# A change to a kernel

A Trainium2 kernel in raw Bass. Each change is traced through the code before it is run; then its result is given, and at the end why.

## The inputs

From the reference program:

~~~python
kernel_name = 'mk_xattn_ffn_d1_seqx_r4_1ec210'
~~~

The reference program's inputs, by name, type and shape:

~~~text
x: float32 [4, 512, 512]
ctx_512: float32 [4, 1601, 128]
L0_xattn_Wq: float32 [2048, 512]
L0_xattn_w_kc_q: float32 [16, 128, 384]
L0_xattn_w_kc_kv: float32 [16, 128, 128]
L0_xattn_W_qr: float32 [16, 384, 64]
L0_xattn_W_kr: float32 [16, 128, 64]
L0_xattn_Wo: float32 [512, 2048]
L0_ffn_router_w: float32 [512, 8]
L0_ffn_router_b: float32 [8]
L0_ffn_expert_w: float32 [8, 512, 512]
L0_ffn_expert_b: float32 [8, 512]
L0_ffn_proj_w: float32 [512, 512]
L0_ffn_proj_b: float32 [512]
L0_ffn_norm_w: float32 [512]
~~~

## The kernel

This version passes the check below. Parts that the changes do not touch are left out, as marked.

~~~python
from contextlib import ExitStack
import numpy as np
import concourse.bass as bass
from concourse import mybir
F32 = mybir.dt.float32
F32R = mybir.dt.float32r
U32 = mybir.dt.uint32
ACT = mybir.ActivationFunctionType
ALU = mybir.AluOpType
AX = mybir.AxisListType
P = 128
B, S, D = 4, 512, 512
L, C = 1601, 128
H, K, CQ, R = 16, 128, 384, 64
E = 8
LT = (L + P - 1) // P
LR = L - (LT - 1) * P
ST = S // P
KD = D // P
QT = CQ // P
CH = 402
CHUNKS = [(c * CH, min(CH, L + 1 - c * CH), min(CH, L - c * CH)) for c in range(4)]
GROUPS = [range(4 * g, min(4 * g + 4, LT)) for g in range(4)]
HW = S // 2
NT = B * ST
LN_EPS, RMS_EPS = 1e-5, 1e-6
WQ = D + CQ
PF, PL = 16 * B, 8
class Place:
    def __init__(self, h, n, p):
        self.h, self.n, self.p = h, n, p
    def has(self, d):
        return self.h is None or 0 <= self.h + d < H
def heads_of(eng, b, step):
    n0 = b * H
    for h in (0, 1):
        step(Place(h, n0 + h, h % 2))
    with eng.Fori(1, H // 2 - 1) as i:
        for p in (0, 1):
            step(Place(None, n0 + i * 2 + p, p))
    for h in range(H - 2, H + 1):
        step(Place(h, n0 + h, h % 2))
def pairs(eng, step):
    for p in (0, 1):
        step(0, p, p, True)
    with eng.Fori(1, H // 2) as i:
        for p in (0, 1):
            step(i, p, i * 2 + p, False)
def build(nc, x, kv, w_first, w_fold, w_score, router_w, router_b, expert_w, expert_b, proj_w,
          proj_b, norm_w, rope_q, rope_k, iota, out):
    with ExitStack() as ctx:
        sem = lambda name: ctx.enter_context(nc.semaphore(name))
        x1_dram = nc.dram_tensor("x1_scratch", (P, NT, D), F32).ap()
        fold_g = nc.dram_tensor("g_scratch", (H, P, CQ), F32).ap()
        fold_o = nc.dram_tensor("wo_scratch", (H, P, D), F32).ap()
# ... lines 56 to 65 left out
def fold_weights(nc, mem, sem, w_fold, w_score, fold_g, fold_o, folds_stored):
    sb = lambda name, shape, dt=F32: mem.enter_context(nc.sbuf_tensor(name, shape, dt))
# ... lines 68 to 70 left out
    bank = [mem.enter_context(nc.psum_tensor(f"fold_ps{i}", [P, 512], F32)) for i in range(4)]
    loaded, made_g, made_o = [sem("fold_loaded0"), sem("fold_loaded1")], sem("made_g"), sem("made_o")
    copied_g, copied_o = sem("copied_g"), sem("copied_o")
    with nc.Block() as block:
        @block.sync
        def _(sp):
            def step(i, p, n, first):
                if p == 0 and not first:
                    sp.wait_ge(made_o, i * 2)
                sp.dma_start(fold_in[p][:], w_fold[bass.ds(n, 1)].rearrange("a p n -> (a p) n")).then_inc(loaded[p], 16)
                sp.dma_start(score_in[p][:], w_score[bass.ds(n, 1)].rearrange("a p n -> (a p) n")).then_inc(loaded[p], 16)
            pairs(sp, step)
        @block.tensor
        def _(pe):
            def step(i, p, n, first):
                pe.wait_ge(loaded[p], i * 32 + 32)
                if p == 0 and not first:
                    pe.wait_ge(copied_g, i * 2)
                    pe.wait_ge(copied_o, i * 2)
                for m in range(QT):
                    mm = nc.tensor.matmul(bank[2 * p][:, m * P:(m + 1) * P], score_in[p][:, m * P:(m + 1) * P],
                                          score_in[p][:, CQ:CQ + C], start=True, stop=True)
                mm.then_inc(made_g, 1)
                nc.tensor.matmul(bank[2 * p + 1][:], fold_in[p][:, 0:C], fold_in[p][:, C:C + D],
                                 start=True, stop=True).then_inc(made_o, 1)
            pairs(pe, step)
        @block.vector
        def _(dve):
            def step(i, p, n, first):
                dve.wait_ge(made_g, n + 1)
                if p == 0 and not first:
                    dve.wait_ge(folds_stored, i * 64)
                nc.vector.tensor_copy(fold_out[p][:, 0:CQ], bank[2 * p][:, 0:CQ]).then_inc(copied_g, 1)
            pairs(dve, step)
        @block.scalar
        def _(act):
            def step(i, p, n, first):
                act.wait_ge(made_o, n + 1)
                if p == 0 and not first:
                    act.wait_ge(folds_stored, i * 64)
                nc.scalar.activation(fold_out[p][:, CQ:CQ + D], bank[2 * p + 1][:], ACT.Copy).then_inc(copied_o, 1)
                act.wait_ge(copied_o, n + 1)
                act.wait_ge(copied_g, n + 1)
                act.dma_start(fold_g[bass.ds(n, 1)].rearrange("a p n -> (a p) n"), fold_out[p][:, 0:CQ]).then_inc(folds_stored, 16)
                act.dma_start(fold_o[bass.ds(n, 1)].rearrange("a p n -> (a p) n"), fold_out[p][:, CQ:CQ + D]).then_inc(folds_stored, 16)
            pairs(act, step)
def attention(nc, mem, sem, x, kv, w_first, fold_g, fold_o, rope_q, rope_k, folds_stored, x1_dram,
              x1_stored):
    sb = lambda name, shape, dt=F32: mem.enter_context(nc.sbuf_tensor(name, shape, dt))
# ... lines 120 to 124 left out
    wo = pair("wo", [P, D])
    qk = pair("qk", [P, S])
    qr = pair("qr", [P, QT, S])
    qc = [pair(f"qc{p}", [P, S]) for p in (0, 1)]
    ctxT = pair("ctxT", [P, S])
# ... lines 130 to 134 left out
    wo_in = sb("wo_in", [P, D])
# ... lines 136 to 150 left out
    with ExitStack() as shared:
        sh = lambda name, shape: shared.enter_context(nc.sbuf_tensor(name, shape, F32))
# ... lines 153 to 155 left out
    psum = lambda name, shape: mem.enter_context(nc.psum_tensor(name, shape, F32))
    score_bank = psum("score_bank", [P, 4, 512])
    turn_bank = [psum(f"turn_bank{i}", [P, 4, P]) for i in (0, 1)]
    ctx_bank = psum("ctx_bank", [P, S])
    item_bank = psum("item_bank", [P, 512])
    tables_in, kv_loaded, krope_in, x_in = sem("tables_in"), sem("kv_loaded"), sem("krope_in"), sem("x_in")
    wq_loaded, wo_loaded = sem("wq_loaded"), sem("wo_loaded")
# ... lines 163 to 167 left out
    wq_hi, wq_lo, wo_hi, wo_lo = sem("wq_hi"), sem("wq_lo"), sem("wo_hi"), sem("wo_lo")
    scores_ready, max_part, nmax_ready = sem("scores_ready"), sem("max_part"), sem("nmax_ready")
    exp_done, sum_done, recip_done = sem("exp_done"), sem("sum_done"), sem("recip_done")
    e_turned, e_hi, e_lo = sem("e_turned"), sem("e_hi"), sem("e_lo")
    pv_done, ctx_hi, ctx_lo = sem("pv_done"), sem("ctx_hi"), sem("ctx_lo")
    qa_ready, qa_hi, qa_lo = sem("qa_ready"), sem("qa_hi"), sem("qa_lo")
# ... lines 174 to 176 left out
    op_ready, op_done = sem("op_ready"), sem("op_done")
    f32 = lambda ap: ap.bitcast(F32)
    with nc.Block() as block:
        @block.sync
        def _(sp):
# ... lines 182 to 185 left out
            one = lambda t, h: t[bass.ds(h, 1)].rearrange("a p n -> (a p) n")
            def load_batch(b, first):
                kv_b = kv[bass.ds(b, 1)]
                if not first:
# ... lines 190 to 192 left out
                if not first:
                    sp.wait_ge(pv_done, b * 2 * H)
                sp.dma_start(cos_k[:], rope_k[0]).then_inc(krope_in, 16)
                sp.dma_start(sin_k[:], rope_k[1]).then_inc(krope_in, 16)
                if not first:
                    sp.wait_ge(x1_stored, b * 16)
                sp.dma_start(x1[:], x[bass.ds(b, 1)].rearrange("a (t p) d -> p (a t) d", p=P)).then_inc(x_in, 16)
                def load_first(h, free):
                    if free is not None:
                        sp.wait_ge(wq_lo, free)
                    sp.dma_start(wq_in[:, 0:WQ], one(w_first, h)).then_inc(wq_loaded, 16)
                    sp.dma_start(wq_in[:, WQ:WQ + CQ], one(fold_g, h)).then_inc(wq_loaded, 16)
                def load_out(h, free):
                    if free is not None:
                        sp.wait_ge(wo_lo, free)
                    sp.dma_start(wo_in[:], one(fold_o, h)).then_inc(wo_loaded, 16)
                load_first(0, None if first else b * H)
                load_first(1, b * H + 1)
                load_out(0, None if first else b * H)
                with sp.Fori(2, H) as h:
                    load_first(h, b * H + h)
# ... lines 214 to 219 left out
        def _(pool):
            nc.gpsimd.memset(ident[:], 0.0).then_inc(ident_zero, 1)
            nc.gpsimd.memset(kv_in[:, LT - 1, :], 0.0).then_inc(pad_ready, 1)
            pool.wait_ge(ident_zero, 1)
            nc.gpsimd.affine_select(out=ident[:], in_=ident[:], compare_op=ALU.not_equal, fill=1.0, base=0,
                                    pattern=[[-1, P]], channel_multiplier=1).then_inc(ident_ready, 1)
            def low(out, full, high):
                return nc.gpsimd.tensor_tensor(out, full, f32(high), ALU.subtract)
            def first_low(n):
                pool.wait_ge(wq_hi, n + 1)
                low(wq[1][:], wq_in[:], wq[0][:]).then_inc(wq_lo, 1)
            def rope(n, m):
                pool.wait_ge(rope_mult, n * 3 + max(2, m + 1))
                nc.gpsimd.tensor_tensor(straight[:, m, :], straight[:, m, :], turned_q[:, m, :], ALU.add).then_inc(rope_sum, 1)
            def rope_low(n, m):
                pool.wait_ge(rope_hi, n * 3 + (m + 1))
                low(qr[1][:, m, :], straight[:, m, :], qr[0][:, m, :]).then_inc(rope_lo, 1)
            def head(at):
                n = at.n
                if at.has(-1):
                    pool.wait_ge(wo_hi, n)
                    low(wo[1][:], wo_in[:], wo[0][:]).then_inc(wo_lo, 1)
                if at.has(1):
                    rope(n + 1, 0)
                    rope(n + 1, 1)
                    rope_low(n + 1, 0)
                    rope_low(n + 1, 1)
                    rope(n + 1, 2)
                    rope_low(n + 1, 2)
                if at.has(2):
                    first_low(n + 2)
            with pool.Fori(0, B) as b:
                n0 = b * H
                first_low(n0)
                for m in range(QT):
                    rope(n0, m)
                    rope_low(n0, m)
                first_low(n0 + 1)
                heads_of(pool, b, head)
        @block.tensor
        def _(pe):
            def split_product(out, w, xx, first, last):
                nc.tensor.matmul(out, w[0], xx[0], start=first, stop=False)
                nc.tensor.matmul(out, w[0], xx[1], start=False, stop=False)
                return nc.tensor.matmul(out, w[1], xx[0], start=False, stop=last)
            def chain_a(n):
                pe.wait_ge(wq_lo, n + 1)
                for k in range(KD):
                    w = [t[:, k * P:(k + 1) * P] for t in wq]
                    mm = split_product(item_bank[:], w, [t[:, k, :] for t in xnT], k == 0, k == KD - 1)
                mm.then_inc(qa_ready, 1)
            def chain_b(n, m):
                if m == 0:
                    pe.wait_ge(qa_lo, n + 1)
                else:
                    pe.wait_ge(rope_mult, n * 3 + m)
                w = [t[:, D + m * P:D + (m + 1) * P] for t in wq]
                split_product(item_bank[:], w, [t[:] for t in qk], True, True).then_inc(qb_ready, 1)
            def chain_c(n):
                pe.wait_ge(rope_mult, n * 3 + 3)
                for m in range(QT):
                    if m != 1:
                        pe.wait_ge(rope_lo, n * 3 + max(2, m + 1))
                    w = [t[:, WQ + m * P:WQ + (m + 1) * P] for t in wq]
                    mm = split_product(item_bank[:], w, [t[:, m, :] for t in qr], m == 0, m == QT - 1)
                mm.then_inc(qc_ready, 1)
            def scores(at, t, c):
                lo, width, _ = CHUNKS[c]
                if t == 0 and c == 0:
                    pe.wait_ge(qc_lo, at.n + 1)
                if t > 0 or at.h != 0:
                    pe.wait_ge(exp_done, at.n * 16 + (4 * t + c - 3))
                q = [w[:, t * P:(t + 1) * P] for w in qc[at.p]]
                split_product(score_bank[:, c, 0:width], q, [k[:, lo:lo + width] for k in kvT], True, True).then_inc(scores_ready, 1)
            def turn(n, h, t, g, added=None):
                if g == 0:
                    pe.wait_ge(exp_done, n * 16 + (4 * t + 4))
                if not (h == 0 and t == 0 and g < 2):
                    pe.wait_ge(e_lo, n * 16 + (4 * t + g - 1))
                if added is not None:
                    pe.wait_ge(op_done, added)
                for i, lt in enumerate(GROUPS[g]):
                    rows = min(P, L - lt * P)
                    mm = nc.tensor.transpose(turn_bank[g % 2][0:rows, i, :], e32[t % 2][:, lt * P:lt * P + rows], ident[:])
                mm.then_inc(e_turned, 1)
            def context(n, half, part, first=False):
                out = ctx_bank[:, half * HW:(half + 1) * HW]
                if part == 0:
                    pe.wait_ge(e_lo, n * 16 + (8 * half + 8))
                    if half == 0 and not first:
                        pe.wait_ge(ctx_lo, n)
                kp, ep = ((0, 0), (0, 1), (1, 0))[part]
                for lt in range(LT):
                    rows = min(P, L - lt * P)
                    mm = nc.tensor.matmul(out, kvl[kp][0:rows, lt, :], eT[half][ep][0:rows, lt, :],
                                          start=(part == 0 and lt == 0), stop=(part == 2 and lt == LT - 1))
                if part == 2:
                    mm.then_inc(pv_done, 1)
            def project(at, j):
                n = at.n - 1
                if j == 0:
                    pe.wait_ge(wo_lo, n + 1)
                    pe.wait_ge(ctx_lo, n + 1)
                if at.has(0):
                    pe.wait_ge(e_lo, at.n * 16 + (8 if j < 2 else 12))
                elif j >= 2:
                    pe.wait_ge(op_done, n * 4 + (j - 1))
                out = turn_bank[j % 2][:].rearrange("p k c -> p (k c)")
                split_product(out, [t[:, j * P:(j + 1) * P] for t in ctxT], [t[:] for t in wo], True, True).then_inc(op_ready, 1)
            def head(at):
                n = at.n
                for t in range(ST):
                    for c in range(4):
                        if at.has(0):
                            scores(at, t, c)
                        if t > 0 and at.has(0):
                            turn(n, at.h, t - 1, c, n * 4 + (c - 3) if t == 3 and c < 2 and at.has(-1) else None)
                        if t == 0 and at.has(-1):
                            turn(n - 1, None, ST - 1, c, n * 4 + (c - 5) if c < 2 and at.has(-2) else None)
                    if t == 0:
                        if at.has(-1):
                            context(n - 1, 0, 2)
                        if at.has(1):
                            chain_a(n + 1)
                    if t == 1:
                        if at.has(1):
                            chain_b(n + 1, 0)
                        if at.has(-1):
                            context(n - 1, 1, 0)
                        if at.has(1):
                            chain_b(n + 1, 1)
                        if at.has(-1):
                            context(n - 1, 1, 1)
                    if t == 2:
                        if at.has(-1):
                            context(n - 1, 1, 2)
                        if at.has(1):
                            chain_b(n + 1, 2)
                        if at.has(-1):
                            project(at, 0)
                            project(at, 1)
                    if t == 3:
                        if at.has(1):
                            chain_c(n + 1)
                        if at.has(0):
                            context(n, 0, 0, at.h == 0)
                        if at.has(-1):
                            project(at, 2)
                        if at.has(0):
                            context(n, 0, 1)
                        if at.has(-1):
                            project(at, 3)
            pe.wait_ge(ident_ready, 1)
            with pe.Fori(0, B) as b:
                for g in range(8):
                    if g >= 2:
                        pe.wait_ge(pro_lo, b * 8 + (g - 1))
                    if g < 4:
                        pe.wait_ge(xn_ready, b * 4 + (g + 1))
                        for k in range(KD):
                            mm = nc.tensor.transpose(turn_bank[g % 2][:, k, :], xn[g % 2][:, k * P:(k + 1) * P], ident[:])
                    else:
                        if g == 4:
                            pe.wait_ge(kv_roped, b + 1)
                        for i, lt in enumerate(GROUPS[g - 4]):
                            mm = nc.tensor.transpose(turn_bank[g % 2][:, i, :], kv_r[:, lt, :], ident[:])
                    mm.then_inc(pro_turned, 1)
                n0 = b * H
                pe.wait_ge(pro_lo, b * 8 + 8)
                chain_a(n0)
                for m in range(QT):
                    chain_b(n0, m)
                chain_c(n0)
                pe.wait_ge(kv_lo, b + 1)
                heads_of(pe, b, head)
        @block.scalar
        def _(act):
            def hi(out, in_):
                return nc.scalar.activation(out, in_, ACT.Copy)
            def chain_hi(n, m):
                act.wait_ge(rope_sum, n * 3 + (m + 1))
                hi(qr[0][:, m, :], straight[:, m, :]).then_inc(rope_hi, 1)
            def turn_hi(n, h, t, g):
                act.wait_ge(e_turned, n * 16 + (4 * t + g + 1))
                half, k = t // 2, len(GROUPS[g])
                rows = P if g < 3 else LR
                if g == 0 and t % 2 == 0 and h != 0:
                    act.wait_ge(pv_done, n * 2 + (half - 1))
                hi(eT[half][0][0:rows, 4 * g:4 * g + k, (t % 2) * P:(t % 2 + 1) * P], turn_bank[g % 2][0:rows, 0:k, :]).then_inc(e_hi, 1)
            def head(at):
                n = at.n
                for t in range(ST):
                    for g in range(4):
                        if t > 0 and at.has(0):
                            turn_hi(n, at.h, t - 1, g)
                        if t == 0 and at.has(-1):
                            turn_hi(n - 1, None, ST - 1, g)
                    if t == 2:
                        if at.has(1):
                            chain_hi(n + 1, 0)
                            chain_hi(n + 1, 1)
                        if at.has(-1):
                            act.wait_ge(pv_done, n * 2)
                            hi(ctxT[0][:], ctx_bank[:]).then_inc(ctx_hi, 1)
                    if t == 3 and at.has(1):
                        act.wait_ge(qc_ready, n + 2)
                        hi(qc[1 - at.p][0][:], item_bank[:]).then_inc(qc_hi, 1)
                    if at.has(0):
                        act.wait_ge(nmax_ready, n * 4 + (t + 1))
                        for c, (lo, _, width) in enumerate(CHUNKS):
                            nc.scalar.activation(e32[t % 2][:, lo:lo + width], score_bank[:, c, 0:width], ACT.Exp,
                                                 bias=nmax[:, at.p, t:t + 1],
                                                 accum_out=sums[:, at.p, t, c:c + 1]).then_inc(exp_done, 1)
                    if t == 0:
                        if at.has(-1):
                            act.wait_ge(wo_loaded, n * 16)
                            if at.has(-2):
                                act.wait_ge(op_ready, n * 4 - 4)
                            hi(wo[0][:], wo_in[:]).then_inc(wo_hi, 1)
                        if at.has(1):
                            act.wait_ge(qa_ready, n + 2)
                            hi(qk[0][:], item_bank[:]).then_inc(qa_hi, 1)
                    if t == 2 and at.has(1):
                        chain_hi(n + 1, 2)
                    if t == 3 and at.has(2):
                        act.wait_ge(wq_loaded, n * 32 + 96)
                        hi(wq[0][:], wq_in[:]).then_inc(wq_hi, 1)
            with act.Fori(0, B) as b:
                n0 = b * H
                act.wait_ge(eps_added, b + 1)
                nc.scalar.activation(std[:], var[:], ACT.Sqrt).then_inc(std_ready, 1)
                act.wait_ge(wq_loaded, n0 * 32 + 32)
                hi(wq[0][:], wq_in[:]).then_inc(wq_hi, 1)
                for g in range(8):
                    act.wait_ge(pro_turned, b * 8 + (g + 1))
                    if g < 4:
                        hi(xnT[0][:, :, g * P:(g + 1) * P], turn_bank[g % 2][:]).then_inc(pro_hi, 1)
                    else:
                        k = len(GROUPS[g - 4])
                        lo = GROUPS[g - 4][0] * P
                        hi(kvT[0][:, lo:lo + k * P], turn_bank[g % 2][:, 0:k, :].rearrange("p k c -> p (k c)")).then_inc(pro_hi, 1)
                hi(kvl[0][:], kv_r[:]).then_inc(kv_hi, 1)
                act.wait_ge(qa_ready, n0 + 1)
                hi(qk[0][:], item_bank[:]).then_inc(qa_hi, 1)
                for m in range(QT):
                    chain_hi(n0, m)
                act.wait_ge(qc_ready, n0 + 1)
                hi(qc[0][0][:], item_bank[:]).then_inc(qc_hi, 1)
                act.wait_ge(wq_loaded, n0 * 32 + 64)
                hi(wq[0][:], wq_in[:]).then_inc(wq_hi, 1)
                heads_of(act, b, head)
                act.wait_ge(op_done, n0 * 4 + 4 * H)
                act.dma_start(x1_dram[:, bass.ds(b * ST, ST), :], x1[:]).then_inc(x1_stored, 16)
        @block.vector
        def _(dve):
            def low(out, full, high):
                return nc.vector.tensor_tensor(out, full, f32(high), ALU.subtract)
            def chain_rope(n, m, first=False):
                dve.wait_ge(qb_ready, n * 3 + (m + 1))
                if m == 0 and not first:
                    dve.wait_ge(rope_lo, n * 3)
                nc.vector.tensor_tensor(straight[:, m, :], item_bank[:], cos_q[:, m, :], ALU.mult)
                if m < 2:
                    nc.vector.tensor_tensor(turned_q[:, 1 - m, :], item_bank[:], sin_q[:, m, :], ALU.mult).then_inc(rope_mult, 1)
                else:
                    nc.vector.tensor_tensor(turned_q[64:P, m, :], item_bank[0:64, :], sin_q[0:64, m, :], ALU.mult)
                    nc.vector.tensor_tensor(turned_q[0:64, m, :], item_bank[64:P, :], sin_q[64:P, m, :], ALU.mult).then_inc(rope_mult, 1)
            def turn_lo(n, t, g):
                dve.wait_ge(e_hi, n * 16 + (4 * t + g + 1))
                half, k = t // 2, len(GROUPS[g])
                rows = P if g < 3 else LR
                cols = slice((t % 2) * P, (t % 2 + 1) * P)
                low(eT[half][1][0:rows, 4 * g:4 * g + k, cols], turn_bank[g % 2][0:rows, 0:k, :],
                    eT[half][0][0:rows, 4 * g:4 * g + k, cols]).then_inc(e_lo, 1)
            def reciprocal(n, p, t):
                dve.wait_ge(exp_done, n * 16 + (4 * t + 4))
                nc.vector.tensor_reduce(rsum[:], sums[:, p, t, :], AX.X, ALU.add).then_inc(sum_done, 1)
                dve.wait_ge(sum_done, n * 4 + (t + 1))
                nc.vector.reciprocal(recip[:, p, t:t + 1], rsum[:]).then_inc(recip_done, 1)
            def add_output(n, p, j, first):
                dve.wait_ge(op_ready, n * 4 + (j + 1))
                if not first:
                    dve.wait_ge(op_done, n * 4 + (j - 3))
                out = turn_bank[j % 2][:].rearrange("p k c -> p (k c)")
                nc.vector.scalar_tensor_tensor(x1[:, j, :], out, recip[:, p, j:j + 1], x1[:, j, :],
                                               ALU.mult, ALU.add).then_inc(op_done, 1)
            def head(at):
                n = at.n
                for t in range(ST):
                    for c, (_, _, width) in enumerate(CHUNKS):
                        if at.has(0):
                            dve.wait_ge(scores_ready, n * 16 + (4 * t + c + 1))
                            nc.vector.tensor_reduce(mx[:, c:c + 1], score_bank[:, c, 0:width], AX.X, ALU.max).then_inc(max_part, 1)
                        if t > 0 and at.has(0):
                            turn_lo(n, t - 1, c)
                        if t == 0 and at.has(-1):
                            turn_lo(n - 1, ST - 1, c)
                    if at.has(0):
                        dve.wait_ge(max_part, n * 16 + (4 * t + 4))
                        nc.vector.tensor_reduce(nmax[:, at.p, t:t + 1], mx[:], AX.X, ALU.max, negate=True).then_inc(nmax_ready, 1)
                    if t > 0 and at.has(0):
                        reciprocal(n, at.p, t - 1)
                    if t == 0 and at.has(-1):
                        reciprocal(n - 1, 1 - at.p, ST - 1)
                    if t == 0 and at.has(1):
                        dve.wait_ge(qa_hi, n + 2)
                        low(qk[1][:], item_bank[:], qk[0][:]).then_inc(qa_lo, 1)
                    if t == 1 and at.has(1):
                        chain_rope(n + 1, 0)
                        chain_rope(n + 1, 1)
                    if t == 2:
                        if at.has(-1):
                            dve.wait_ge(ctx_hi, n)
                            low(ctxT[1][:], ctx_bank[:], ctxT[0][:]).then_inc(ctx_lo, 1)
                        if at.has(1):
                            chain_rope(n + 1, 2)
                        if at.has(-1):
                            add_output(n - 1, 1 - at.p, 0, at.h == 1)
                            add_output(n - 1, 1 - at.p, 1, at.h == 1)
                    if t == 3:
                        if at.has(1):
                            dve.wait_ge(qc_hi, n + 2)
                            low(qc[1 - at.p][1][:], item_bank[:], qc[1 - at.p][0][:]).then_inc(qc_lo, 1)
                        if at.has(-1):
                            add_output(n - 1, 1 - at.p, 2, at.h == 1)
                            add_output(n - 1, 1 - at.p, 3, at.h == 1)
            dve.wait_ge(tables_in, 32)
            with dve.Fori(0, B) as b:
                n0 = b * H
                dve.wait_ge(x_in, b * 16 + 16)
                for t in range(ST):
# ... lines 551 to 555 left out
                dve.wait_ge(var_ready, b * 4 + 4)
                nc.vector.tensor_scalar(var[:], mv[:, :, 1], LN_EPS, None, ALU.add).then_inc(eps_added, 1)
                dve.wait_ge(std_ready, b + 1)
                nc.vector.reciprocal(rstd[:], std[:]).then_inc(rstd_ready, 1)
                dve.wait_ge(rstd_ready, b + 1)
                def norm(t):
                    if t >= 2:
                        dve.wait_ge(pro_turned, b * 8 + (t - 1))
                    nc.vector.tensor_scalar(xn[t % 2][:], x1[:, t, :], mv[:, t, 0:1], rstd[:, t:t + 1],
                                            ALU.subtract, ALU.mult).then_inc(xn_ready, 1)
# ... lines 566 to 575 left out
                for g in range(8):
                    dve.wait_ge(pro_hi, b * 8 + (g + 1))
                    if g < 4:
                        low(xnT[1][:, :, g * P:(g + 1) * P], turn_bank[g % 2][:], xnT[0][:, :, g * P:(g + 1) * P]).then_inc(pro_lo, 1)
                        if g < 2:
                            norm(g + 2)
# ... lines 582 to 586 left out
                dve.wait_ge(kv_hi, b + 1)
                low(kvl[1][:], kv_r[:], kvl[0][:]).then_inc(kv_lo, 1)
                dve.wait_ge(qa_hi, n0 + 1)
                low(qk[1][:], item_bank[:], qk[0][:]).then_inc(qa_lo, 1)
                for m in range(QT):
                    chain_rope(n0, m, True)
                dve.wait_ge(qc_hi, n0 + 1)
                low(qc[0][1][:], item_bank[:], qc[0][0][:]).then_inc(qc_lo, 1)
                heads_of(dve, b, head)
def experts(nc, mem, sem, x1_dram, x1_stored, router_w, router_b, expert_w, expert_b, proj_w, proj_b,
            norm_w, iota, out):
    sb = lambda name, shape, dt=F32: mem.enter_context(nc.sbuf_tensor(name, shape, dt))
# ... lines 599 to 619 left out
    psum = lambda name, shape: mem.enter_context(nc.psum_tensor(name, shape, F32))
# ... lines 621 to 628 left out
    PIECES = E * KD // 2 + KD // 2
# ... lines 630 to 632 left out
    with nc.Block() as block:
# ... lines 634 to 646 left out
            def load_norm(n):
                sp.wait_ge(s["z_ready"], n)
                sp.dma_start(x_norm[:], x1_rows[:, bass.ds(n, 1)].rearrange("p a d -> p (a d)")).then_inc(s["xn_in"], 16)
# ... lines 650 to 659 left out
        @block.gpsimd
        def _(pool):
            nc.gpsimd.memset(ident[:], 0.0).then_inc(s["id_zero"], 1)
            pool.wait_ge(s["id_zero"], 1)
            nc.gpsimd.affine_select(out=ident[:], in_=ident[:], compare_op=ALU.not_equal, fill=1.0, base=0,
                                    pattern=[[-1, P]], channel_multiplier=1).then_inc(s["id_ready"], 1)
            pool.wait_ge(s["small_in"], 16 * (5 + E))
            x1_rows = x1_dram
            out_rows = out.rearrange("b s d -> (b s) d").rearrange("(n p) d -> p n d", p=P)
            one = lambda v, n: v[:, bass.ds(n, 1)].rearrange("p a d -> p (a d)")
            def store(n):
                pool.wait_ge(s["fin_ready"], n + 1)
                pool.wait_ge(s["res_in"], n * 16 + 16)
                nc.gpsimd.tensor_tensor(y[:], y[:], x_res[:], ALU.add).then_inc(s["out_ready"], 1)
                pool.wait_ge(s["out_ready"], n + 1)
                pool.dma_start(one(out_rows, n), y[:]).then_inc(s["out_stored"], 16)
            pool.wait_ge(s["z_ready"], 1)
            nc.gpsimd.tensor_tensor(z_res[0][:], z[:], pb[:], ALU.add).then_inc(s["res_ready"], 1)
            pool.dma_start(x_res[:], x1_rows[:, 0, :]).then_inc(s["res_in"], 16)
            pool.wait_ge(s["z_ready"], 2)
            nc.gpsimd.tensor_tensor(z_res[1][:], z[:], pb[:], ALU.add).then_inc(s["res_ready"], 1)
            with pool.Fori(0, NT // 2 - 1) as i:
                for p in (0, 1):
                    n = i * 2 + p
                    store(n)
                    pool.dma_start(x_res[:], one(x1_rows, n + 1)).then_inc(s["res_in"], 16)
                    pool.wait_ge(s["z_ready"], n + 3)
                    nc.gpsimd.tensor_tensor(z_res[p][:], z[:], pb[:], ALU.add).then_inc(s["res_ready"], 1)
            store(NT - 2)
            pool.dma_start(x_res[:], x1_rows[:, NT - 1, :]).then_inc(s["res_in"], 16)
            store(NT - 1)
            pool.wait_ge(s["out_stored"], 16 * NT)
        @block.tensor
        def _(pe):
            def split_product(out_ap, w, xx, first, last):
                nc.tensor.matmul(out_ap, w[0], xx[0], start=first, stop=False)
                nc.tensor.matmul(out_ap, w[0], xx[1], start=False, stop=False)
                return nc.tensor.matmul(out_ap, w[1], xx[0], start=False, stop=last)
            def turn(bank, src, done):
                for k in range(KD):
                    mm = nc.tensor.transpose(bank[:, k, :], src[:, k * P:(k + 1) * P], ident[:])
                mm.then_inc(done, 1)
            def over_width(bank, w, x_of, done):
                for k in range(KD):
                    mm = split_product(bank, [t[:, k, :] for t in w], x_of(k), k == 0, k == KD - 1)
                mm.then_inc(done, 1)
            def turn_z(n):
                pe.wait_ge(s["z_ready"], n + 1)
                turn(z_bank, z, s["z_turned"])
            def route(n, p):
                pe.wait_ge(s["z_lo"], n + 1)
                over_width(router_bank[:, 0:E], zT[p], lambda k: [t[:, k, :] for t in rw], s["routed"])
# ... lines 712 to 738 left out
        def _(act):
            def hi(out_ap, in_):
                return nc.scalar.activation(out_ap, in_, ACT.Copy)
            def z_root(n):
                act.wait_ge(s["z_var"], n + 1)
                nc.scalar.activation(std, var, ACT.Sqrt).then_inc(s["z_std"], 1)
            def z_high(n, p):
                act.wait_ge(s["z_turned"], n + 1)
                hi(zT[p][0][:], z_bank[:]).then_inc(s["z_hi"], 1)
            def ratio_of(n):
                act.wait_ge(s["diff_ready"], n + 1)
                nc.scalar.activation(ratio, diff, ACT.Exp).then_inc(s["ratio_ready"], 1)
            def tile(at):
                n, p = at.n, at.p
                for e in range(E):
# ... lines 754 to 756 left out
                    if e == 2 and at.has(-1):
                        act.wait_ge(s["comb_turned"], n)
                        hi(combT[0][:], comb_bank[:]).then_inc(s["comb_hi"], 1)
                    if e == 4 and at.has(1):
                        z_high(n + 1, 1 - p)
# ... lines 762 to 771 left out
            act.wait_ge(s["small_in"], 16 * (5 + E))
            hi(rw[0][:], rw_in[:]).then_inc(s["rw_hi"], 1)
            z_root(0)
            z_high(0, 0)
            z_root(1)
            ratio_of(0)
            for t in range(PIECES):
                w, r = piece(t)
                act.wait_ge(s[f"stage_in{t % 2}"], 16 * (t // 2 + 1))
                hi(w[0][:, 2 * r:2 * r + 2, :], stage[t % 2][:]).then_inc(s["w_hi"], 1)
            heads_of(act, 0, tile)
        @block.vector
        def _(dve):
            def low(out_ap, full, high):
                return nc.vector.tensor_tensor(out_ap, full, f32(high), ALU.subtract)
            def z_stats(n):
                dve.wait_ge(s["xn_in"], n * 16 + 16)
                nc.vector.bn_stats(stats, x_norm[:]).then_inc(s["z_stat"], 1)
                dve.wait_ge(s["z_stat"], n + 1)
                nc.vector.memset(col(56), 0.0)
                nc.vector.bn_aggr(mv, stats).then_inc(s["z_mv"], 1)
                dve.wait_ge(s["z_mv"], n + 1)
                nc.vector.tensor_scalar(var, small[:, 7:8], LN_EPS, None, ALU.add).then_inc(s["z_var"], 1)
            def z_norm(n):
                dve.wait_ge(s["z_std"], n + 1)
                nc.vector.reciprocal(rstd, std).then_inc(s["z_rstd"], 1)
                dve.wait_ge(s["z_rstd"], n + 1)
                dve.wait_ge(s["z_turned"], n)
                dve.wait_ge(s["res_ready"], n)
                nc.vector.tensor_scalar(z[:], x_norm[:], small[:, 6:7], rstd, ALU.subtract, ALU.mult).then_inc(s["z_ready"], 1)
            def z_low(n, p):
                dve.wait_ge(s["z_hi"], n + 1)
                low(zT[p][1][:], z_bank[:], zT[p][0][:]).then_inc(s["z_lo"], 1)
            def pick(n):
                def step(i, ins):
                    ins.then_inc(s["route_step"], 1)
                    dve.wait_ge(s["route_step"], n * 9 + (i + 1))
# ... lines 809 to 817 left out
            def weigh(n, p):
                def step(i, ins):
                    ins.then_inc(s["route_step"], 1)
                    dve.wait_ge(s["route_step"], n * 9 + (i + 1))
                dve.wait_ge(s["ratio_ready"], n + 1)
                step(5, nc.vector.tensor_scalar(den, ratio, 1.0, None, ALU.add))
                step(6, nc.vector.reciprocal(w1, den))
                step(7, nc.vector.tensor_tensor(w2, ratio, w1, ALU.mult))
                step(8, nc.vector.tensor_scalar(hot1, hot1, w1, None, ALU.mult))
                nc.vector.scalar_tensor_tensor(full_w[p][:], hot2, w2, hot1, ALU.mult, ALU.add).then_inc(s["weights_ready"], 1)
            def combine(at, e):
                n, p = at.n, at.p
                dve.wait_ge(s["act_done"], n * E + (e + 1))
                w = full_w[p][:, e:e + 1]
                if e == 0:
                    dve.wait_ge(s["weights_ready"], n + 1)
                    nc.vector.tensor_scalar(comb[p][:], hid[0][:], w, None, ALU.mult).then_inc(s["comb_step"], 1)
                else:
                    dve.wait_ge(s["comb_step"], n * E + e)
                    nc.vector.scalar_tensor_tensor(comb[p][:], hid[e % 2][:], w, comb[p][:], ALU.mult, ALU.add).then_inc(s["comb_step"], 1)
            def tile(at):
                n, p = at.n, at.p
                for e in range(E):
# ... lines 841 to 849 left out
                    if e == 2 and at.has(-1):
                        dve.wait_ge(s["comb_hi"], n)
                        low(combT[1][:], comb_bank[:], combT[0][:]).then_inc(s["comb_lo"], 1)
                    if e == 4 and at.has(1):
                        z_low(n + 1, 1 - p)
# ... lines 855 to 876 left out
            dve.wait_ge(s["rw_hi"], 1)
            low(rw[1][:], rw_in[:], rw[0][:]).then_inc(s["rw_lo"], 1)
            z_stats(0)
            z_norm(0)
# ... lines 881 to 884 left out
            for t in range(PIECES):
                w, r = piece(t)
                dve.wait_ge(s["w_hi"], t + 1)
                low(w[1][:, 2 * r:2 * r + 2, :], stage[t % 2][:], w[0][:, 2 * r:2 * r + 2, :]).then_inc(s["w_lo"], 1)
            heads_of(dve, 0, tile)
def _rope(length, dim):
    inv = np.float32(1.0) / np.float32(10000.0) ** (np.arange(0, dim, 2, dtype=np.float32) / np.float32(dim))
    f = np.arange(length, dtype=np.float32)[:, None] * inv[None, :].astype(np.float32)
    return np.repeat(np.sin(f), 2, axis=-1), np.repeat(np.cos(f), 2, axis=-1)
# ... lines 894 to 898 left out
    wo = a["L0_xattn_Wo"].reshape(D, H, K).transpose(1, 2, 0)
# ... lines 900 to 919 left out
def kernel(**inputs):
    import concourse.bacc as _bacc
    from concourse.bass_utils import run_bass_kernel_spmd as _run
    nc = _bacc.Bacc("TRN2", target_bir_lowering=False, num_devices=1)
    arrays = {f"in_{k}": np.ascontiguousarray(v) for k, v in _layout(inputs).items()}
    args = [nc.dram_tensor(k, v.shape, mybir.dt.from_np(v.dtype), kind="ExternalInput").ap()
            for k, v in arrays.items()]
    args.append(nc.dram_tensor("out_dram", (B, S, D), F32, kind="ExternalOutput").ap())
    build(nc, *args)
    return _run(nc, [arrays], core_ids=[0]).results[0]["out_dram"]
~~~

## The check

Each version is built for the chip and then run in the instruction-level simulator with its race detector on. The run must end, and the outputs must be finite and agree with the reference within bounds. A version can fail by a data race, a semaphore race, a deadlock, NaN or inf, wrong values, a read of memory that it has not written, or a refusal by the build. The simulator fills memory that was never written with NaN and refuses most reads of bytes that still belong to an earlier tile.

## Change 1, to the kernel above

~~~diff
--- before.py
+++ after.py
@@ -25,7 +25,8 @@
 NT = B * ST
 LN_EPS, RMS_EPS = 1e-5, 1e-6
 WQ = D + CQ
-PF, PL = 16 * B, 8
+AK = 2
+HI_AT = 0
 class Place:
     def __init__(self, h, n, p):
         self.h, self.n, self.p = h, n, p
@@ -236,9 +237,6 @@
                 low(qr[1][:, m, :], straight[:, m, :], qr[0][:, m, :]).then_inc(rope_lo, 1)
             def head(at):
                 n = at.n
-                if at.has(-1):
-                    pool.wait_ge(wo_hi, n)
-                    low(wo[1][:], wo_in[:], wo[0][:]).then_inc(wo_lo, 1)
                 if at.has(1):
                     rope(n + 1, 0)
                     rope(n + 1, 1)
@@ -248,6 +246,9 @@
                     rope_low(n + 1, 2)
                 if at.has(2):
                     first_low(n + 2)
+                if at.has(0):
+                    pool.wait_ge(wo_hi, n + 1)
+                    low(wo[1][:], wo_in[:], wo[0][:]).then_inc(wo_lo, 1)
             with pool.Fori(0, B) as b:
                 n0 = b * H
                 first_low(n0)
@@ -262,12 +263,14 @@
                 nc.tensor.matmul(out, w[0], xx[0], start=first, stop=False)
                 nc.tensor.matmul(out, w[0], xx[1], start=False, stop=False)
                 return nc.tensor.matmul(out, w[1], xx[0], start=False, stop=last)
-            def chain_a(n):
-                pe.wait_ge(wq_lo, n + 1)
-                for k in range(KD):
+            def chain_a(n, part):
+                if part[0] == 0:
+                    pe.wait_ge(wq_lo, n + 1)
+                for k in part:
                     w = [t[:, k * P:(k + 1) * P] for t in wq]
                     mm = split_product(item_bank[:], w, [t[:, k, :] for t in xnT], k == 0, k == KD - 1)
-                mm.then_inc(qa_ready, 1)
+                if part[-1] == KD - 1:
+                    mm.then_inc(qa_ready, 1)
             def chain_b(n, m):
                 if m == 0:
                     pe.wait_ge(qa_lo, n + 1)
@@ -292,8 +295,9 @@
                 q = [w[:, t * P:(t + 1) * P] for w in qc[at.p]]
                 split_product(score_bank[:, c, 0:width], q, [k[:, lo:lo + width] for k in kvT], True, True).then_inc(scores_ready, 1)
             def turn(n, h, t, g, added=None):
-                if g == 0:
-                    pe.wait_ge(exp_done, n * 16 + (4 * t + 4))
+                if g < 3:
+                    last_key = min((GROUPS[g][-1] + 1) * P, L)
+                    pe.wait_ge(exp_done, n * 16 + (4 * t + -(-last_key // CH)))
                 if not (h == 0 and t == 0 and g < 2):
                     pe.wait_ge(e_lo, n * 16 + (4 * t + g - 1))
                 if added is not None:
@@ -306,8 +310,8 @@
                 out = ctx_bank[:, half * HW:(half + 1) * HW]
                 if part == 0:
                     pe.wait_ge(e_lo, n * 16 + (8 * half + 8))
-                    if half == 0 and not first:
-                        pe.wait_ge(ctx_lo, n)
+                    if not first:
+                        pe.wait_ge(ctx_lo, n * 2 + (half - 1))
                 kp, ep = ((0, 0), (0, 1), (1, 0))[part]
                 for lt in range(LT):
                     rows = min(P, L - lt * P)
@@ -319,9 +323,10 @@
                 n = at.n - 1
                 if j == 0:
                     pe.wait_ge(wo_lo, n + 1)
-                    pe.wait_ge(ctx_lo, n + 1)
-                if at.has(0):
-                    pe.wait_ge(e_lo, at.n * 16 + (8 if j < 2 else 12))
+                if j % 2 == 0:
+                    pe.wait_ge(ctx_lo, n * 2 + (j // 2 + 1))
+                if at.has(0) or j < 2:
+                    pe.wait_ge(e_lo, at.n * 16 + ((j - 1) if j < 2 else (j + 9)))
                 elif j >= 2:
                     pe.wait_ge(op_done, n * 4 + (j - 1))
                 out = turn_bank[j % 2][:].rearrange("p k c -> p (k c)")
@@ -333,42 +338,42 @@
                         if at.has(0):
                             scores(at, t, c)
                         if t > 0 and at.has(0):
-                            turn(n, at.h, t - 1, c, n * 4 + (c - 3) if t == 3 and c < 2 and at.has(-1) else None)
+                            turn(n, at.h, t - 1, c, n * 4 + (c - 3) if t == 1 and c < 2 and at.has(-1) else None)
                         if t == 0 and at.has(-1):
                             turn(n - 1, None, ST - 1, c, n * 4 + (c - 5) if c < 2 and at.has(-2) else None)
                     if t == 0:
                         if at.has(-1):
                             context(n - 1, 0, 2)
                         if at.has(1):
-                            chain_a(n + 1)
+                            chain_a(n + 1, range(0, AK))
+                        if at.has(-1):
+                            project(at, 0)
+                            project(at, 1)
+                        if at.has(1):
+                            chain_a(n + 1, range(AK, KD))
                     if t == 1:
                         if at.has(1):
                             chain_b(n + 1, 0)
                         if at.has(-1):
-                            context(n - 1, 1, 0)
+                            context(n - 1, 1, 0, at.h == 1)
+                            context(n - 1, 1, 1)
                         if at.has(1):
                             chain_b(n + 1, 1)
-                        if at.has(-1):
-                            context(n - 1, 1, 1)
                     if t == 2:
                         if at.has(-1):
                             context(n - 1, 1, 2)
                         if at.has(1):
                             chain_b(n + 1, 2)
-                        if at.has(-1):
-                            project(at, 0)
-                            project(at, 1)
+                        if at.has(0):
+                            context(n, 0, 0, at.h == 0)
                     if t == 3:
                         if at.has(1):
                             chain_c(n + 1)
-                        if at.has(0):
-                            context(n, 0, 0, at.h == 0)
                         if at.has(-1):
                             project(at, 2)
+                            project(at, 3)
                         if at.has(0):
                             context(n, 0, 1)
-                        if at.has(-1):
-                            project(at, 3)
             pe.wait_ge(ident_ready, 1)
             with pe.Fori(0, B) as b:
                 for g in range(8):
@@ -386,7 +391,7 @@
                     mm.then_inc(pro_turned, 1)
                 n0 = b * H
                 pe.wait_ge(pro_lo, b * 8 + 8)
-                chain_a(n0)
+                chain_a(n0, range(KD))
                 for m in range(QT):
                     chain_b(n0, m)
                 chain_c(n0)
@@ -406,6 +411,10 @@
                 if g == 0 and t % 2 == 0 and h != 0:
                     act.wait_ge(pv_done, n * 2 + (half - 1))
                 hi(eT[half][0][0:rows, 4 * g:4 * g + k, (t % 2) * P:(t % 2 + 1) * P], turn_bank[g % 2][0:rows, 0:k, :]).then_inc(e_hi, 1)
+            def context_hi(n, half):
+                act.wait_ge(pv_done, n * 2 + (half + 1))
+                cols = slice(half * HW, (half + 1) * HW)
+                hi(ctxT[0][:, cols], ctx_bank[:, cols]).then_inc(ctx_hi, 1)
             def head(at):
                 n = at.n
                 for t in range(ST):
@@ -414,13 +423,13 @@
                             turn_hi(n, at.h, t - 1, g)
                         if t == 0 and at.has(-1):
                             turn_hi(n - 1, None, ST - 1, g)
-                    if t == 2:
-                        if at.has(1):
-                            chain_hi(n + 1, 0)
-                            chain_hi(n + 1, 1)
-                        if at.has(-1):
-                            act.wait_ge(pv_done, n * 2)
-                            hi(ctxT[0][:], ctx_bank[:]).then_inc(ctx_hi, 1)
+                        if t == 3 and g == HI_AT and at.has(1):
+                            chain_hi(n + 1, 2)
+                    if t == 2 and at.has(1):
+                        chain_hi(n + 1, 0)
+                        chain_hi(n + 1, 1)
+                    if t == 0 and at.has(-1):
+                        context_hi(n - 1, 0)
                     if t == 3 and at.has(1):
                         act.wait_ge(qc_ready, n + 2)
                         hi(qc[1 - at.p][0][:], item_bank[:]).then_inc(qc_hi, 1)
@@ -430,20 +439,19 @@
                             nc.scalar.activation(e32[t % 2][:, lo:lo + width], score_bank[:, c, 0:width], ACT.Exp,
                                                  bias=nmax[:, at.p, t:t + 1],
                                                  accum_out=sums[:, at.p, t, c:c + 1]).then_inc(exp_done, 1)
-                    if t == 0:
-                        if at.has(-1):
-                            act.wait_ge(wo_loaded, n * 16)
-                            if at.has(-2):
-                                act.wait_ge(op_ready, n * 4 - 4)
-                            hi(wo[0][:], wo_in[:]).then_inc(wo_hi, 1)
-                        if at.has(1):
-                            act.wait_ge(qa_ready, n + 2)
-                            hi(qk[0][:], item_bank[:]).then_inc(qa_hi, 1)
-                    if t == 2 and at.has(1):
-                        chain_hi(n + 1, 2)
+                    if t == 0 and at.has(1):
+                        act.wait_ge(qa_ready, n + 2)
+                        hi(qk[0][:], item_bank[:]).then_inc(qa_hi, 1)
+                    if t == 2 and at.has(-1):
+                        context_hi(n - 1, 1)
                     if t == 3 and at.has(2):
                         act.wait_ge(wq_loaded, n * 32 + 96)
                         hi(wq[0][:], wq_in[:]).then_inc(wq_hi, 1)
+                    if t == 3 and at.has(0):
+                        act.wait_ge(wo_loaded, n * 16 + 16)
+                        if at.has(-1):
+                            act.wait_ge(op_ready, n * 4)
+                        hi(wo[0][:], wo_in[:]).then_inc(wo_hi, 1)
             with act.Fori(0, B) as b:
                 n0 = b * H
                 act.wait_ge(eps_added, b + 1)
@@ -496,6 +504,10 @@
                 nc.vector.tensor_reduce(rsum[:], sums[:, p, t, :], AX.X, ALU.add).then_inc(sum_done, 1)
                 dve.wait_ge(sum_done, n * 4 + (t + 1))
                 nc.vector.reciprocal(recip[:, p, t:t + 1], rsum[:]).then_inc(recip_done, 1)
+            def context_lo(n, half):
+                dve.wait_ge(ctx_hi, n * 2 + (half + 1))
+                cols = slice(half * HW, (half + 1) * HW)
+                low(ctxT[1][:, cols], ctx_bank[:, cols], ctxT[0][:, cols]).then_inc(ctx_lo, 1)
             def add_output(n, p, j, first):
                 dve.wait_ge(op_ready, n * 4 + (j + 1))
                 if not first:
@@ -521,6 +533,10 @@
                         reciprocal(n, at.p, t - 1)
                     if t == 0 and at.has(-1):
                         reciprocal(n - 1, 1 - at.p, ST - 1)
+                    if t == 0 and at.has(-1):
+                        context_lo(n - 1, 0)
+                        add_output(n - 1, 1 - at.p, 0, at.h == 1)
+                        add_output(n - 1, 1 - at.p, 1, at.h == 1)
                     if t == 0 and at.has(1):
                         dve.wait_ge(qa_hi, n + 2)
                         low(qk[1][:], item_bank[:], qk[0][:]).then_inc(qa_lo, 1)
@@ -528,14 +544,10 @@
                         chain_rope(n + 1, 0)
                         chain_rope(n + 1, 1)
                     if t == 2:
-                        if at.has(-1):
-                            dve.wait_ge(ctx_hi, n)
-                            low(ctxT[1][:], ctx_bank[:], ctxT[0][:]).then_inc(ctx_lo, 1)
                         if at.has(1):
                             chain_rope(n + 1, 2)
                         if at.has(-1):
-                            add_output(n - 1, 1 - at.p, 0, at.h == 1)
-                            add_output(n - 1, 1 - at.p, 1, at.h == 1)
+                            context_lo(n - 1, 1)
                     if t == 3:
                         if at.has(1):
                             dve.wait_ge(qc_hi, n + 2)
~~~

### Trace

1. The hunks, in order.
 - Constants: `PF, PL` go, `AK = 2` and `HI_AT = 0` come.
 - Pool: the `wo[1]` low half moves from the next head's start to the same head's end (`wo_hi`, `wo_lo`).
 - PE `chain_a`: split into parts (`item_bank`, `qa_ready`).
 - PE `turn`: waits on `exp_done` per key group (`e32`).
 - PE `context`, `project`: `ctx_lo` counted per half; new `e_lo` counts (`ctx_bank`, `turn_bank`).
 - PE `head`: projections 0 and 1 move to t=0, `context(n, 0, 0)` moves to t=2.
 - ACT: `context_hi` per half, `chain_hi(n + 1, 2)` moves into t=3, `hi(wo[0])` moves to t=3.
 - DVE: `context_lo` per half, `add_output` 0 and 1 move to t=0.

2. Names. No printed line uses `PF` or `PL`. Parts of `build` and the table code are left out, so a use there cannot be excluded. `AK`, `HI_AT` and `KD` are defined before use.

3. `wo` chain. Is `wo[0]` overwritten under a projection? ACT in head n waits `op_ready, n * 4`, all four projections of head n-1, and `wo_loaded, n * 16 + 16`, its own load. Head 0 of a later batch skips the `op_ready` wait, but ACT has already passed `act.wait_ge(op_done, n0 * 4 + 4 * H)`. Pool waits `wo_hi, n + 1` before it writes `wo[1]`. PE had waited for the older `wo_lo` before those projections, so Pool's older read of `wo[0]` is finished too.

4. Can the SP queue block this chain? The printed order is `load_first(0)`, `load_first(1)`, `load_out(0)`, then `load_first(h)` from h=2. Head 0 at t=3 needs `wq_loaded` 96, the h=2 load, whose wait is `wq_lo` 2, met before the heads start. ACT does `hi(wq)` before `hi(wo)`, and Pool does `first_low(n + 2)` before the `wo` low. An output load that follows `load_first` in the loop therefore closes no cycle. The rest of that loop is left out.

5. `turn` on `exp_done`. `GROUPS` end at keys 512, 1024, 1536 and 1601. The ceilings over 402 are 2, 3, 4, and group 3 inherits 4 from group 2. Two exps cover 804 keys, three cover 1206, four cover 1601. While group 0 is read, chunk 2 writes from column 804, so the bytes are disjoint. Overwriting `e32` two steps later follows ACT's `e_turned` waits. This closes.

6. Projections on the turn banks. In head n, j=0 waits `e_lo` n*16-1, which is `turn_lo(n-1, 3, 2)`, bank 0. j=1 waits n*16, group 3, bank 1. At t=3, j=2 waits n*16+11 and j=3 waits n*16+12, again groups 2 and 3. The next users are `turn(n, 0, c)` at t=1, with `op_done` n*4-3 and n*4-2: additions 0 and 1 of head n-1. At the next t=0 the counts c-5 give additions 2 and 3 of head n-2. The drain place H still takes the `e_lo` waits for j<2 and uses `op_done` n*4+1 and n*4+2 of its own head for j=2 and 3. All banks are drained before reuse.

7. The split `chain_a`. Products k=0,1, then two projections in other banks, then k=2,3. `k == 0` starts and `k == KD - 1` stops. `item_bank` is not written by the projections, and `qa_ready` still rises once. The accumulation is intact.

8. Deadlock at t=0. PE waits at `project(at, 0)` for `ctx_lo` 2(n-1)+1. DVE gives it after `ctx_hi`, which ACT gives after `pv_done` 2(n-1)+1, raised by `context(n - 1, 0, 2)` earlier on PE. ACT reaches that before its exps, and DVE issues `nmax_ready` before `context_lo`. DVE then waits for `op_ready`, and PE needs nothing later from DVE first. At t=3 `chain_hi(n + 1, 2)` needs `chain_rope` 2 of t=2, which precedes DVE's wait for `ctx_hi`. No cycle is found.

9. `recip`. Additions 0 and 1 read columns 0 and 1, written at t=1 and t=2 of the preceding head. Their `op_ready` follows PE's wait on a later DVE `e_lo`, so the statistic is not fresh from an adjacent instruction. Column 3, just written at t=0, is read only at t=3.

10. `ctxT` reuse. `context_hi(n-1, 0)` writes columns 0 to 255. Their last readers, projections 0 and 1 of head n-2, precede `context(n-1, 0, 2)` on PE, and the Trainium skill's TensorE page states that matmuls complete in program order. The `pv_done` wait covers them. The other half has projections 2 and 3 at the preceding t=3, also earlier. This closes.

11. `ctx_bank` counts. `context(n, 0, 0)` waits `ctx_lo` 2n-1, half 0 of head n-1; `context(n, 1, 0)` waits 2n, half 1 of head n-1. For n=1 these are 1 and 2. In a later batch the skipped first waits are covered by the drain's projection 2, which waits for both halves. Bytes of one half are therefore safe.

12. Is the whole bank safe? `ctx_bank` is [128, 512] fp32, 2 KiB per partition, so both halves lie in one bank and all four quadrants. Head 1, t=2: PE runs `context(0, 1, 2)`, raising `pv_done` to 2, then `chain_b(2, 2)`, then `context(1, 0, 0)`. Its waits are `e_lo` 24 and `ctx_lo` 1; the second was met at t=0. It then writes columns 0 to 255.

13. ACT in that head does its t=2 exps and then `context_hi(0, 1)`, which waits `pv_done` 2 and reads columns 256 to 511. DVE follows with `context_lo(0, 1)`, reading the same columns and raising `ctx_lo` to 2. PE does not wait for 2 until `project(at, 2)` at t=3, after `context(1, 0, 0)` has been issued. In the other direction ACT waits only for `pv_done` 2, raised before the new matmuls. So 13 matmul writes are unordered against an ACT read and a DVE read in one bank.

14. Do disjoint columns excuse it? The Trainium skill's PSUM page says that two engines on the same bank and quadrant collide even at disjoint columns, and asks for guards by bank and quadrant. The first matmul with `start` also acts on the whole bank's written bits, although half 1's data survive. The removed code made `context(n, 0, 0)` wait for the full read of the earlier head, so the exclusion is lost here.

15. Correcting the scope of step 12: the conflict does not arise at t=1. There `context(n - 1, 1, 0)` follows `project(at, 0)`, which waited for the half-0 `ctx_lo`. The same holds for `context(n, 0, 1)`, after projection 2. Only the t=2 part is exposed.

16. Weighing. The counts, buffers and queue orders close, and the finite values would be right if only bytes mattered. The fault found is the unordered same-bank access of steps 12 and 13, in every head from 1 to 15 of each batch. Four exps on ACT take about as long as PE's remaining context part and chain, so an overlap in time is likely as well. If the detector compares only byte ranges the version passes; judged by bank, the forecast is a data race between PE and ACT or DVE on `ctx_bank`.

Verdict before the run: it fails with a data race (chance of passing: 42 in 100).

### Result

The version failed with a data race.

~~~text
PsumBankConflict: PSUM bank conflict (core 0): Activation READ(ctx_bank) and the earlier PE WRITE(ctx_bank) both use PSUM bank 6, partitions 0-31, and nothing orders them: the earlier instruction is PE instruction #433 and engine Activation is only synchronized with PE instructions through #417.
Prior Instruction I-1154 :  PE Matmult out=[dt.float32@ctx_bank_set:[[512, 128], [1, 256]]] in=[dt.float32r@eT0_hi_set+3072:[[3328, 65], [1, 256]], dt.float32r@kvl_hi_set+1536:[[1664, 65], [1, 128]]] start_tensor_calc=False stop_tensor_calc=False tile_size=(128, 128) tile_position=(0, 0) 
Current Instruction I-3055 : ACT Activation wait:S[pv_done]>=R[Activation_tmp_3052] out=[dt.float32r@ctxT_hi_set+256:[[512, 128], [1, 256]]] in=[dt.float32@ctx_bank_set+256:[[512, 128], [1, 256]], 0, 1, 0] func=ActivationFunctionType.Copy  update:S[ctx_hi]++1
~~~

## Trying a fix

Steps 12 and 13 found it. PE #417 ends `context(n - 1, 1, 2)`; three `chain_b` and 13 `context(n, 0, 0)` matmuls give #433, the write to `ctx_bank` in bank 6. ACT's read at `ctx_bank_set+256` is `context_hi(n - 1, 1)`, waiting only on `pv_done`.

~~~diff
--- before.py
+++ after.py
@@ -312,5 +312,5 @@
                     pe.wait_ge(e_lo, n * 16 + (8 * half + 8))
                     if not first:
-                        pe.wait_ge(ctx_lo, n * 2 + (half - 1))
+                        pe.wait_ge(ctx_lo, n * 2)
                 kp, ep = ((0, 0), (0, 1), (1, 0))[part]
                 for lt in range(LT):
~~~

Count 2n is `context_lo(n - 1, 1)`, itself behind `ctx_hi`, so both half-1 reads end before `context(n, 0, 0)` writes. Half 1 already waited for 2n. The new risk is a cycle at t=2, but `scores`, `context(n - 1, 1, 2)` and `chain_b(n + 1, 2)`, which ACT and DVE need first, precede the wait. The other `ctx_bank` writes stand behind `project`'s waits. A fault hidden elsewhere remains possible, though the turn-bank counts close. Chance of passing: 90 in 100.

The patched version passed the check.

The pass confirms that waiting for `ctx_lo` 2n orders both half-1 reads before `context(n, 0, 0)`, with no deadlock in the simulator; the patched version was not run on a chip. The patch cures the fault and keeps the change's halves and call places. It gives up the overlap of that context part, and of PE work queued behind it, with the half-1 drain.

## Why change 1 failed

The rule is the message's and the one the Trainium skill's PSUM page gives: order engines by bank and quadrant, even at disjoint columns. Before the change, `ctx_lo, n` made the first new matmul wait until the whole bank had been drained. A chip would be harmed whenever the accesses overlap: the page gives wrong reads and status 1004.

The trace in hindsight. The forecast was right. Steps 12 to 14 decided it and hold: the `ctx_lo` count of 1 against 2, `pv_done` raised before the new matmuls, and the bank rule. The result settles the doubt in step 16 about "only byte ranges": the checker judges by bank. The message names only the Activation read; the DVE read of step 13 was left exposed by the same wait, and the patched version orders both. Step 16's "take about as long" rests on a guess, which the order argument did not need. Steps 2 and 4 touched left-out lines and said so. The patched version's pass shows no second fault behind the first.

To carry over. When a drain of a PSUM tile is split into halves with a counted semaphore, check whether both halves share a bank and a quadrant; if so, each new matmul into one half must be ordered, before or after, against the other engines' reads of either half.
